# A change to a kernel

A Trainium2 kernel in Tile for eight cores. Each change is traced through the code before it is run; then its result is given, and at the end why.

## The reference

~~~python
import numpy as np
import jax
import jax.numpy as jnp
def _softmax(x, axis=-1):
    return jax.nn.softmax(x, axis=axis)
def _gelu(x):
    return jax.nn.gelu(x, approximate=True)
def _silu(x):
    return jax.nn.silu(x)
def _sigmoid(x):
    return jax.nn.sigmoid(x)
def _layernorm(x, axis=-1, eps=1e-05):
    m = jnp.mean(x, axis=axis, keepdims=True)
    v = jnp.var(x, axis=axis, keepdims=True)
    return (x - m) / jnp.sqrt(v + eps)
def _scatter_add(tgt, idx, src, axis=0):
    return tgt.at[idx].add(src)
def _segment_sum(src, seg, n):
    return jax.ops.segment_sum(src, seg, n)
kernel_name = 'mk_seq_postln_d1_jaxref_r8_bf8921'
def setup_float32(seed: int=0):
    np.random.seed(seed)
    _w = jnp.asarray
    def _L0_attn_setup():
        import jax, jax.numpy as jnp
        import numpy as np
        DIM = 128
        HEADS = 16
        DIM_HEAD = 64
        key = jax.random.key(0)
        ks = jax.random.split(key, 6)
        inner = HEADS * DIM_HEAD
        s = lambda fan_in: 1.0 / np.sqrt(fan_in)
        return {'x': jax.random.normal(ks[0], (4, 512, DIM), dtype=jnp.float32), 'W_qkv': jax.random.normal(ks[1], (DIM, inner * 3), dtype=jnp.float32) * s(DIM), 'W_f': jax.random.normal(ks[2], (DIM_HEAD, DIM_HEAD), dtype=jnp.float32) * s(DIM_HEAD), 'b_f': jax.random.normal(ks[3], (DIM_HEAD,), dtype=jnp.float32) * 0.01, 'W_out': jax.random.normal(ks[4], (inner, DIM), dtype=jnp.float32) * s(inner), 'b_out': jax.random.normal(ks[5], (DIM,), dtype=jnp.float32) * 0.01}
    _L0_attn_in = _L0_attn_setup()
    def _L0_ffn_setup():
        import jax, jax.numpy as jnp
        import numpy as np
        NUM_EXPERTS = 8
        TOP_K = 2
        key = jax.random.key(0)
        ks = jax.random.split(key, 6)
        B, S, D, F = (2, 256, 128, 512)
        E = NUM_EXPERTS
        sd = 1.0 / np.sqrt(D)
        sf = 1.0 / np.sqrt(F)
        return {'x': jax.random.normal(ks[0], (B, S, D), dtype=jnp.float32), 'gate_w': jax.random.normal(ks[1], (E, D), dtype=jnp.float32) * sd, 'w1': jax.random.uniform(ks[2], (F, E, D), dtype=jnp.float32, minval=-sd, maxval=sd), 'b1': jax.random.uniform(ks[3], (E, F), dtype=jnp.float32, minval=-sd, maxval=sd), 'w2': jax.random.uniform(ks[4], (D, E, F), dtype=jnp.float32, minval=-sf, maxval=sf), 'b2': jax.random.uniform(ks[5], (E, D), dtype=jnp.float32, minval=-sf, maxval=sf)}
    _L0_ffn_in = _L0_ffn_setup()
    _d = {'L0_attn_x': _L0_attn_in['x'], 'L0_attn_W_qkv': _L0_attn_in['W_qkv'], 'L0_attn_W_f': _L0_attn_in['W_f'], 'L0_attn_b_f': _L0_attn_in['b_f'], 'L0_attn_W_out': _L0_attn_in['W_out'], 'L0_attn_b_out': _L0_attn_in['b_out'], 'L0_ffn_gate_w': _L0_ffn_in['gate_w'], 'L0_ffn_w1': _L0_ffn_in['w1'], 'L0_ffn_b1': _L0_ffn_in['b1'], 'L0_ffn_w2': _L0_ffn_in['w2'], 'L0_ffn_b2': _L0_ffn_in['b2']}
    _x0 = _d['L0_attn_x']
    _d['L0_attn_x'] = jax.random.normal(jax.random.fold_in(jax.random.key(0), 1), (8, 512, 128), dtype=_x0.dtype)
    del _x0
    return _d
def reference_float32(L0_attn_x, L0_attn_W_qkv, L0_attn_W_f, L0_attn_b_f, L0_attn_W_out, L0_attn_b_out, L0_ffn_gate_w, L0_ffn_w1, L0_ffn_b1, L0_ffn_w2, L0_ffn_b2):
    def _L0_attn_ref(x, W_qkv, W_f, b_f, W_out, b_out):
        import jax, jax.numpy as jnp
        import numpy as np
        DIM = 128
        HEADS = 16
        DIM_HEAD = 64
        B, N, C = x.shape
        H, D = (HEADS, DIM_HEAD)
        qkv = x @ W_qkv
        q, k, v = jnp.split(qkv, 3, axis=-1)
        reshape = lambda t: t.reshape(B, N, H, D).transpose(0, 2, 1, 3)
        q, k, v = (reshape(q), reshape(k), reshape(v))
        fmap = lambda t: jax.nn.relu(t @ W_f + b_f)
        q = fmap(q)
        k = fmap(k)
        kv = jnp.einsum('bhnd,bhne->bhde', k, v)
        out = jnp.einsum('bhnd,bhde->bhne', q, kv)
        k_sum = k.sum(axis=2)
        normalizer = jnp.einsum('bhnd,bhd->bhn', q, k_sum)
        out = out / (normalizer[..., None] + 1e-06)
        out = out.transpose(0, 2, 1, 3).reshape(B, N, H * D)
        return out @ W_out + b_out
    def _L0_ffn_ref(x, gate_w, w1, b1, w2, b2):
        import jax, jax.numpy as jnp
        import numpy as np
        NUM_EXPERTS = 8
        TOP_K = 2
        logits = jnp.einsum('bsd,ed->bse', x, gate_w)
        probs = jax.nn.softmax(logits, axis=-1)
        topk_probs, topk_idx = jax.lax.top_k(probs, TOP_K)
        oh = jax.nn.one_hot(topk_idx, NUM_EXPERTS, dtype=x.dtype)
        h = jnp.einsum('bsd,fed,bske->bskf', x, w1, oh)
        h = h + jnp.take(b1, topk_idx, axis=0)
        h = jax.nn.gelu(h)
        y = jnp.einsum('bskf,def,bske->bskd', h, w2, oh)
        y = y + jnp.take(b2, topk_idx, axis=0)
        out = jnp.sum(y * topk_probs[..., None], axis=-2)
        return out
    x = L0_attn_x
    x = _layernorm(x + _L0_attn_ref(x, L0_attn_W_qkv, L0_attn_W_f, L0_attn_b_f, L0_attn_W_out, L0_attn_b_out), axis=-1)
    x = _layernorm(x + _L0_ffn_ref(x, L0_ffn_gate_w, L0_ffn_w1, L0_ffn_b1, L0_ffn_w2, L0_ffn_b2), axis=-1)
    return x
_drawn_inputs = setup_float32
def setup_float32(seed=0):
    import zlib
    import numpy as np
    out = dict(_drawn_inputs(seed))
    spreads = {}
    factors = {'L0_attn_b_f': 8.0, 'L0_attn_b_out': 4.464, 'L0_ffn_b1': 7.025, 'L0_ffn_b2': 4.959}
    for name, (base, spread) in spreads.items():
        noise = np.random.default_rng([zlib.crc32(name.encode()), seed]).standard_normal(out[name].shape)
        drawn = base * np.exp(spread * noise) if base else spread * noise
        out[name] = jnp.asarray(drawn.astype(out[name].dtype))
    for name, factor in factors.items():
        out[name] = (out[name] * factor).astype(out[name].dtype)
    return out
def setup_inputs():
    return {k: jnp.asarray(v).astype(jnp.bfloat16) for k, v in setup_float32(0).items()}
def reference(**inputs):
    out = reference_float32(**{k: v.astype(jnp.float32) for k, v in inputs.items()})
    return jax.tree.map(lambda v: v.astype(jnp.bfloat16), out)
~~~

## The kernel

This version passes the check below.

~~~python
import concourse.bass as bass
from concourse import mybir
from concourse.masks import make_identity
from collections import deque
from contextlib import ExitStack
F32 = mybir.dt.float32
BF = mybir.dt.bfloat16
A = mybir.ActivationFunctionType
ALU = mybir.AluOpType
AX = mybir.AxisListType
def input_shard_spec():
    return {"L0_attn_x": (("core_a", "core_b", "hbm"), None, None)}
def kernel(tc, ins, outs):
    nc = tc.nc
    x = ins["L0_attn_x"]
    wqkv = ins["L0_attn_W_qkv"]
    wf = ins["L0_attn_W_f"]
    bfv = ins["L0_attn_b_f"]
    wo = ins["L0_attn_W_out"]
    bo = ins["L0_attn_b_out"]
    gw = ins["L0_ffn_gate_w"]
    w1 = ins["L0_ffn_w1"]
    b1 = ins["L0_ffn_b1"]
    w2 = ins["L0_ffn_w2"]
    b2 = ins["L0_ffn_b2"]
    out = outs[0]
    ET = mybir.EngineType
    with ExitStack() as st:
        cp = st.enter_context(tc.sbuf_pool(name="const", bufs=1))
        wk = st.enter_context(tc.sbuf_pool(name="work", bufs=3))
        sm = st.enter_context(tc.sbuf_pool(name="small", bufs=2))
        pa = st.enter_context(tc.psum_pool(name="pa", bufs=2))
        pb = st.enter_context(tc.psum_pool(name="pb", bufs=4))
        def C(shape, dt, name):
            return cp.tile(shape, dt, name=name)
        def PA():
            return pa.tile([128, 1024], F32, name="pat", tag="a")
        def PB():
            return pb.tile([128, 512], F32, name="pbt", tag="b")
        xtm = C([128, 4, 128], BF, "xtm")
        xT = C([128, 4, 128], BF, "xT")
        wqkT = C([128, 16, 128], BF, "wqkT")
        wf2 = C([128, 64], BF, "wf2")
        w1n = C([128, 4, 8, 128], BF, "w1n")
        w1s = C([128, 8, 4, 128], BF, "w1s")
        wv = C([128, 1024], BF, "wv")
        wos = C([128, 8, 128], BF, "wos")
        w2T = C([128, 32, 128], BF, "w2T")
        w1T = C([128, 4096], BF, "w1T")
        brep = C([128, 128], BF, "brep")
        nb = C([128, 64], BF, "nb")
        bcol = C([128, 1], F32, "bcol")
        b512 = C([128, 1], F32, "b512")
        borep = C([128, 128], BF, "borep")
        b2p = C([128, 128], BF, "b2p")
        bgp = C([128, 128], BF, "bgp")
        bgs = C([128, 128], BF, "bgs")
        gwT = C([128, 8], BF, "gwT")
        cst = C([128, 128], BF, "cst")
        ones = C([128, 1], BF, "ones")
        ident = C([128, 128], BF, "ident")
        warm = C([128, 8], F32, "warm")
        wrm = C([128, 128], BF, "wrm")
        sel = C([128, 2], F32, "sel")
        mh = C([128, 4], F32, "mh")
        rec = C([128, 64], BF, "rec")
        xs1 = C([128, 128], F32, "xs1")
        xs2 = C([128, 128], F32, "xs2")
        xsum = C([128, 128], BF, "xsum")
        kvT = C([128, 8, 128], BF, "kvT")
        x1m = C([128, 4, 129], BF, "x1m")
        gatep = C([128, 4, 128], BF, "gatep")
        wqf = C([128, 2048], BF, "wqf")
        kp = C([128, 4, 1024], BF, "kp")
        qp = C([128, 8, 512], BF, "qp")
        qs = C([128, 8, 512], BF, "qs")
        Kd = C([128, 8, 2], BF, "Kd")
        gt = C([128, 1024], BF, "gt")
        rn = C([128, 64], F32, "rn")
        M = C([128, 8, 128], BF, "M")
        x1T = C([128, 4, 128], BF, "x1T")
        acc = C([128, 4, 128], F32, "acc")
        accb = C([128, 4, 128], F32, "accb")
        gate = C([128, 4, 8], F32, "gate")
        of = C([128, 4, 128], BF, "of")
        every = [C([128, 8, 128], BF, f"every{h}") for h in range(4)]
        ms = st.enter_context(ExitStack())
        ms.enter_context(tc.manual_schedule(engines={ET.PE, ET.Activation, ET.DVE, ET.Pool, ET.SP}))
        nc.sync.dma_start(out=wqkT[:, 8:16, :], in_=wqkv[:, 1024:2048], transpose=True)
        nc.scalar.dma_start(out=wf2[:], in_=wf[:, :].unsqueeze(0).broadcast_to([2, 64, 64]))
        nc.scalar.dma_start(out=xtm[:], in_=x[0].rearrange("(p t) c -> p t c", t=4))
        nc.vector.memset(warm[:], 0.0)
        nc.scalar.activation(warm[:], warm[:], A.Gelu_apprx_tanh)
        nc.vector.memset(wrm[:], 0.0)
        nc.vector.memset(cst[:], 1.0 / 128)
        nc.vector.memset(ones[:], 1.0)
        nc.vector.memset(bgp[:], 0.0)
        nc.vector.memset(bgs[:], 0.0)
        nc.vector.memset(b2p[:], 0.0)
        nc.gpsimd.dma_start(out=brep[:], in_=bfv[:].unsqueeze(0).unsqueeze(0).broadcast_to([128, 2, 64]))
        make_identity(nc, ident[:])
        nc.gpsimd.dma_start(out=bgp[0:32, :], in_=b1[:, :].rearrange("e (t f) -> (e t) f", f=128))
        nc.gpsimd.dma_start(out=bgp[32:40, :], in_=gw[:, :])
        nc.gpsimd.dma_start(out=borep[:], in_=bo[:].unsqueeze(0).broadcast_to([128, 128]))
        nc.gpsimd.dma_start(out=b2p[0:8, :], in_=b2[:, :])
        nc.sync.dma_start(out=wqkT[:, 0:8, :], in_=wqkv[:, 0:1024], transpose=True)
        w1r = w1[:, :, :].rearrange("(t p) e d -> p t e d", p=128)
        for h in range(2):
            nc.sync.dma_start(out=w1n[:, :, 4 * h:4 * h + 4, :], in_=w1r[:, :, 4 * h:4 * h + 4, :])
        nc.sync.dma_start(out=wv[:], in_=wqkv[:, 2048:3072])
        nc.sync.dma_start(out=wos[:], in_=wo[:, :].rearrange("(j p) c -> p j c", p=128))
        nc.vector.memset(sel[:], 0.0)
        nc.vector.memset(sel[0:64, 0:1], 1.0)
        nc.vector.memset(sel[64:128, 1:2], 1.0)
        nc.vector.memset(mh[:], -0.5)
        nc.vector.memset(kvT[:], 0.0)
        nc.vector.memset(x1m[:], 1.0)
        nc.vector.memset(gatep[:], 0.0)
        nc.gpsimd.tensor_tensor(xs1[:], xtm[:, 0], xtm[:, 1], ALU.add)
        nc.gpsimd.tensor_tensor(xs2[:], xtm[:, 2], xtm[:, 3], ALU.add)
        nc.gpsimd.tensor_tensor(xsum[:], xs1[:], xs2[:], ALU.add)
        pw = PB()
        for i in range(24):
            nc.tensor.matmul(pw[:, 0:128], wrm[:], wrm[:], start=True, stop=True)
        wqf4 = wqf[:].rearrange("p (g j r d) -> p g r j d", g=2, r=2, d=64)
        def fold(g, dst):
            for b in range(8):
                for r in range(2):
                    rs = slice(64 * r, 64 * r + 64)
                    nc.tensor.matmul(dst[r][:, b * 64:(b + 1) * 64], wqkT[rs, g * 8 + b, :], wf2[rs, :], start=True, stop=True)
        pfk = [PB(), PB()]
        fold(1, pfk)
        pxt = pb.tile([128, 4, 128], BF, name="pxt", tag="b")
        for t in range(4):
            nc.tensor.transpose(pxt[:, t], xtm[:, t], ident[:])
        pfk4 = [p[:].rearrange("p (j d) -> p j d", j=8) for p in pfk]
        nc.scalar.activation(wqf4[:, 1, 0, 0:4], pfk4[0][:, 0:4], A.Copy)
        nc.scalar.activation(wqf4[:, 1, 0, 4:8], pfk4[0][:, 4:8], A.Copy)
        nc.vector.tensor_copy(wqf4[:, 1, 1, 0:4], pfk4[1][:, 0:4])
        nc.vector.tensor_copy(xT[:], pxt[:])
        nc.vector.tensor_copy(wqf4[:, 1, 1, 4:8], pfk4[1][:, 4:8])
        xT2 = xT[:].rearrange("p t n -> p (t n)")
        nc.vector.tensor_scalar(nb[:], brep[:, 0:64], -1.0, None, ALU.mult)
        pbc = PB()
        nc.tensor.matmul(pbc[:, 0:1], brep[:], cst[:, 0:1], start=True, stop=True)
        nc.vector.tensor_copy(bcol[:], pbc[:, 0:1])
        pfq = PA()
        fold(0, [pfq[:, 0:512], pfq[:, 512:1024]])
        pfq4 = pfq[:].rearrange("p (r j d) -> p r j d", r=2, d=64)
        for hj in range(2):
            nc.scalar.activation(wqf4[:, 0, :, 4 * hj:4 * hj + 4], pfq4[:, :, 4 * hj:4 * hj + 4], A.Copy)
        nc.vector.tensor_copy(bgs[0:32, :], bgp[0:32, :])
        nc.vector.tensor_scalar(bgs[32:40, 1:128], bgp[32:40, 0:127], bgp[32:40, 127:128], None, ALU.subtract)
        nb8 = nb[:].unsqueeze(1).broadcast_to([128, 8, 64])
        def ksum(t):
            for j in range(8):
                nc.tensor.matmul(pks[:, 4 * j + t:4 * j + t + 1], kp[:, t, j * 128:(j + 1) * 128], ones[:], start=True, stop=True)
        def GT(t, gs=(0, 1)):
            for g in gs:
                nc.tensor.matmul(pG[g][:, 0:512], xtm[:, t], kp[:, t, g * 512:(g + 1) * 512], start=False, stop=(t == 3))
        def kq_k(i):
            t, g = divmod(i, 2)
            pk = PB()
            nc.tensor.matmul(pk[:], xT[:, t], wqf[:, 1024 + g * 512:1024 + (g + 1) * 512], start=True, stop=True)
            nc.vector.tensor_tensor(
                kp[:, t, g * 512:(g + 1) * 512].rearrange("p (h d) -> p h d", h=8),
                pk[:].rearrange("p (h d) -> p h d", h=8), nb8, ALU.max)
        def kq_q(j):
            pq = PB()
            nc.tensor.matmul(pq[:], wqf[:, j * 128:(j + 1) * 128], xT2, start=True, stop=True)
            nc.scalar.activation(qp[:, j], pq[:], A.Relu, bias=bcol[:, 0:1])
        kq_k(0)
        kq_k(1)
        kq_q(0)
        pbg = pa.tile([128, 128], BF, name="pbg", tag="a")
        nc.tensor.transpose(pbg[:], bgs[:], ident[:])
        nc.vector.tensor_copy(w1s[:, :, :, 0:1].rearrange("p e t o -> p (e t o)"), pbg[:, 0:32])
        nc.vector.tensor_copy(gwT[:], pbg[:, 32:40])
        pG = [PA(), PA()]
        pks = pG[1][:, 512:544]
        kq_k(2)
        kq_q(1)
        for g in range(2):
            nc.tensor.matmul(pG[g][:, 0:512].rearrange("p (h d) -> p h d", h=8), xsum[:],
                             brep[:, 0:64].unsqueeze(1).broadcast_to([128, 8, 64]), start=True, stop=False)
        for i in range(3, 8):
            kq_k(i)
            kq_q(i - 1)
            if i == 4:
                ksum(0)
        kq_q(7)
        w2f = w2[:, :, :].rearrange("d e f -> d (e f)")
        for q in range(4):
            e0_, e1_ = 2 * q, 2 * q + 2
            nc.gpsimd.tensor_tensor(
                w1s[:, e0_:e1_, :, 1:128].rearrange("p e t d -> p t e d"),
                w1n[:, :, e0_:e1_, 0:127],
                w1n[:, :, e0_:e1_, 127:128].broadcast_to([128, 4, 2, 127]),
                ALU.subtract,
            )
            nc.sync.dma_start(
                out=w1T[:, q * 1024:(q + 1) * 1024].rearrange("p (b f) -> p b f", f=128),
                in_=w1s[:, e0_:e1_].rearrange("p e t d -> p (e t d)"),
                transpose=True,
            )
            if q < 2:
                nc.sync.dma_start(out=w2T[:, q * 16:(q + 1) * 16, :], in_=w2f[:, q * 2048:(q + 1) * 2048], transpose=True)
        ksum(1)
        ksum(2)
        ksum(3)
        nc.vector.tensor_scalar(b512[:], bcol[:], 512.0, None, ALU.mult)
        ks1 = C([128, 8], F32, "ks1")
        nc.vector.reduce_sum(ks1[:], pks.rearrange("p (j t) -> p j t", t=4), axis=AX.X)
        nc.vector.scalar_tensor_tensor(
            Kd[:], ks1[:].unsqueeze(2).broadcast_to([128, 8, 2]), b512[:, 0:1],
            sel[:].unsqueeze(1).broadcast_to([128, 8, 2]), ALU.add, ALU.mult)
        for g in range(2):
            for t in range(4):
                GT(t, (g,))
            if g == 0:
                nc.scalar.activation(gt[:, 0:512], pG[0][:, 0:512], A.Copy)
            else:
                nc.vector.tensor_copy(gt[:, 512:1024], pG[1][:, 0:512])
        pkv = {}
        def kv_mm(g):
            pkv[g] = PB()
            for j in range(4):
                jj = 4 * g + j
                nc.tensor.matmul(pkv[g][:, j * 128:(j + 1) * 128], wv[:, jj * 128:(jj + 1) * 128], gt[:, jj * 128:(jj + 1) * 128], start=True, stop=True)
        def kv_ev(g):
            p3 = pkv[g][:].rearrange("p (j d) -> p j d", j=4)
            sl = slice(4 * g, 4 * g + 4)
            nc.scalar.activation(kvT[0:64, sl, 0:64], p3[0:64, :, 0:64], A.Copy)
            nc.scalar.activation(kvT[64:128, sl, 64:128], p3[64:128, :, 64:128], A.Copy)
        kv_mm(0)
        kv_ev(0)
        pn = PB()
        pn3 = pn[:, 0:64].rearrange("p (t h) -> p t h", t=4)
        for t in range(4):
            for j in range(8):
                nc.tensor.matmul(pn3[:, t, 2 * j:2 * j + 2], qp[:, j, t * 128:(t + 1) * 128], Kd[:, j], start=True, stop=True)
        nc.vector.tensor_scalar_add(rn[:], pn[:, 0:64], 1e-6)
        with nc.allow_low_precision(reason="bf16 matmul operand"):
            nc.vector.reciprocal(rec[:, 0:16], rn[:, 0:16])
            nc.vector.reciprocal(rec[:, 16:64], rn[:, 16:64])
        Mf = M[:].rearrange("p j c -> p (j c)")
        def M_mm(g):
            p = PB()
            for j in range(4):
                jj = 4 * g + j
                nc.tensor.matmul(p[:, j * 128:(j + 1) * 128], kvT[:, jj], wos[:, jj], start=True, stop=True)
            nc.scalar.activation(Mf[:, g * 512:(g + 1) * 512], p[:], A.Copy)
        pf = [None] * 4
        def bcast(t):
            p = pb.tile([128, 8, 128], BF, name="pbcst", tag="b")
            for j in range(8):
                for r in range(2):
                    c = t * 16 + 2 * j + r
                    nc.tensor.transpose(p[64 * r:64 * r + 64, j], rec[:, c:c + 1].broadcast_to([128, 64]), ident[:])
            tok = slice(t * 128, (t + 1) * 128)
            return lambda: nc.vector.tensor_tensor(qs[:, :, tok], qp[:, :, tok], p[:], ALU.mult)
        def final(t):
            p = PA() if t < 2 else PB()
            o = p[:, 0:128]
            pf[t] = o
            nc.tensor.matmul(o, xT[:, t], ident[:], start=True, stop=False)
            nc.tensor.matmul(o, cst[:], borep[:], start=False, stop=False)
            for j in range(8):
                nc.tensor.matmul(o, qs[:, j, t * 128:(t + 1) * 128], M[:, j], start=False, stop=(j == 7))
        mvs = {}
        def bn(key, src):
            bst = sm.tile([128, 6], F32, name="bst")
            nc.vector.bn_stats(bst[:], src)
            mvs[key] = bst
        def agg(key):
            bst = mvs.pop(key)
            mv = sm.tile([128, 2], F32, name="mv")
            ve = sm.tile([128, 1], F32, name="ve")
            rstd = sm.tile([128, 1], F32, name="rstd")
            nc.vector.bn_aggr(mv[:], bst[:])
            nc.vector.tensor_scalar_add(ve[:], mv[:, 1:2], 1e-5)
            nc.gpsimd.tensor_tensor(rstd[:], ve[:], mh[:, 0:1], ALU.pow)
            mvs[key] = (mv, rstd)
        def stats(key, src):
            bn(key, src)
            agg(key)
        def apply1(t):
            mv, rstd = mvs.pop(("a", t))
            nc.vector.tensor_scalar(x1m[:, t, 1:129], pf[t], mv[:, 0:1], rstd[:, 0:1], ALU.subtract, ALU.mult)
        def tr(t):
            pt = pb.tile([128, 128], BF, name="pt", tag="b")
            nc.tensor.transpose(pt[:], x1m[:, t, 0:128], ident[:])
            nc.vector.tensor_copy(x1T[:, t], pt[:])
        kv_mm(1)
        kv_ev(1)
        M_mm(0)
        m0 = bcast(0)
        M_mm(1)
        m0()
        m1 = bcast(1)
        final(0)
        m1()
        m2 = bcast(2)
        bn(("a", 0), pf[0])
        final(1)
        agg(("a", 0))
        m2()
        m3 = bcast(3)
        bn(("a", 1), pf[1])
        apply1(0)
        tr(0)
        agg(("a", 1))
        m3()
        rt = {}
        def logits(hf):
            rt[hf] = pl = PB()
            for tt in range(2):
                nc.tensor.matmul(pl[:, tt * 8:(tt + 1) * 8], x1T[:, 2 * hf + tt], gwT[:], start=True, stop=True)
        def router(hf):
            ts = slice(2 * hf, 2 * hf + 2)
            S = [128, 2, 8]
            mx, z, mk, th, den, dr, ex = (sm.tile(S, F32, name=n) for n in ("mx", "z", "mk", "th", "den", "dr", "ex"))
            sme = sm.tile([128, 2], F32, name="sme")
            smr = sm.tile([128, 2], F32, name="smr")
            pl3 = rt[hf][:, 0:16].rearrange("p (t e) -> p t e", t=2)
            def s0():
                for tt in range(2):
                    nc.vector.max(mx[:, tt], pl3[:, tt])
            def s1():
                nc.vector.tensor_tensor(z[:], pl3, mx[:, :, 0:1].broadcast_to(S), ALU.subtract)
                nc.vector.tensor_tensor(mk[:], pl3, mx[:, :, 1:2].broadcast_to(S), ALU.is_ge)
                nc.scalar.activation(th[:], z[:], A.Tanh, scale=0.5)
            def s2():
                nc.vector.tensor_scalar(den[:], th[:], -1.0, 1.0, ALU.mult, ALU.add)
            def s3():
                nc.vector.reciprocal(dr[:], den[:])
            def s4():
                nc.vector.scalar_tensor_tensor(ex[:], th[:], 1.0, dr[:], ALU.add, ALU.mult)
            def s5():
                nc.vector.reduce_sum(sme[:], ex[:], axis=AX.X)
            def s6():
                nc.vector.reciprocal(smr[:], sme[:])
            def s7():
                for tt in range(2):
                    nc.vector.scalar_tensor_tensor(gate[:, 2 * hf + tt], ex[:, tt], smr[:, tt:tt + 1], mk[:, tt], ALU.mult, ALU.mult)
                nc.gpsimd.tensor_copy(gatep[:, ts, 0:8], gate[:, ts])
            return [s0, s1, s2, s3, s4, s5, s6, s7]
        gTs = C([128, 4, 128], BF, "gTs")
        b2s = {}
        pgts = {}
        def b2T(hf):
            pgts[hf] = pgt = pb.tile([128, 2, 128], BF, name="pgt", tag="b")
            for tt in range(2):
                nc.tensor.transpose(pgt[:, tt], gatep[:, 2 * hf + tt], ident[:])
        def b2C(hf):
            nc.vector.tensor_copy(gTs[:, 2 * hf:2 * hf + 2], pgts.pop(hf)[:])
        def b2M(t):
            b2s[t] = PB()
            nc.tensor.matmul(b2s[t][:, 0:128], gTs[:, t], b2p[:], start=True, stop=True)
            if t:
                nc.scalar.activation(accb[:, t], b2s.pop(t)[:, 0:128], A.Copy)
        outv = out[:, :, :].rearrange("b (p t) c -> p b t c", t=4)
        hs_, hTs, ys = {}, {}, {}
        def H(s):
            t, ep = divmod(s, 4)
            p = PA()
            for r in range(2):
                for ft in range(4):
                    i = (2 * ep + r) * 4 + ft
                    nc.tensor.matmul(p[:, (r * 4 + ft) * 128:(r * 4 + ft + 1) * 128], w1T[:, i * 128:(i + 1) * 128], x1T[:, t], start=True, stop=True)
            hs_[s] = p
        def G(s):
            hT = wk.tile([128, 8, 128], BF, name="hT")
            nc.scalar.activation(hT[:].rearrange("p f n -> p (f n)"), hs_.pop(s)[:], A.Gelu_apprx_tanh)
            hTs[s] = hT
        def Y(s):
            t, ep = divmod(s, 4)
            hT = hTs.pop(s)
            y = PB()
            ys[s] = [y[:, 0:128], y[:, 128:256] if s < 15 else PB()[:, 0:128]]
            for r in range(2):
                for ft in range(4):
                    nc.tensor.matmul(ys[s][r], hT[:, r * 4 + ft, :], w2T[:, (2 * ep + r) * 4 + ft, :], start=(ft == 0), stop=(ft == 3))
        fill = deque()
        def filler():
            for _ in range(2 if len(fill) > 4 else 1):
                if fill:
                    fill.popleft()()
        def AC(s):
            t, ep = divmod(s, 4)
            y = ys.pop(s)
            for r in range(2):
                e = 2 * ep + r
                a_ = (acc, accb)[r][:, t]
                if e == 1 and t == 0:
                    nc.vector.tensor_scalar(a_, y[r], gate[:, t, e:e + 1], None, ALU.mult)
                else:
                    in1 = x1m[:, t, 1:129] if e == 0 else a_
                    nc.vector.scalar_tensor_tensor(a_, y[r], gate[:, t, e:e + 1], in1, ALU.mult, ALU.add)
                filler()
        def ln2_steps(t):
            key = ("b", t)
            st_ = {}
            def add():
                nc.vector.tensor_tensor(acc[:, t], acc[:, t], accb[:, t], ALU.add)
            def ag():
                bst = mvs[key]
                st_["mv"] = mv = sm.tile([128, 2], F32, name="mv")
                nc.vector.bn_aggr(mv[:], bst[:])
            def pw_():
                mv = st_["mv"]
                ve = sm.tile([128, 1], F32, name="ve")
                rstd = sm.tile([128, 1], F32, name="rstd")
                nc.vector.tensor_scalar_add(ve[:], mv[:, 1:2], 1e-5)
                nc.gpsimd.tensor_tensor(rstd[:], ve[:], mh[:, 0:1], ALU.pow)
                mvs[key] = (mv, rstd)
            def ap():
                LN2(t)
                send(t)
            skip = [lambda: None] * (2 if t < 3 else 0)
            return [add, lambda: bn(key, acc[:, t]), ag, pw_] + skip + [ap]
        def LN2(t):
            mv, rstd = mvs.pop(("b", t))
            nc.vector.tensor_scalar(of[:, t], acc[:, t], mv[:, 0:1], rstd[:, 0:1], ALU.subtract, ALU.mult)
        H(0)
        G(0)
        final(2)
        apply1(1)
        tr(1)
        H(1)
        G(1)
        logits(0)
        final(3)
        r0 = router(0)
        r0[0]()
        r0[1]()
        bn(("a", 2), pf[2])
        agg(("a", 2))
        r0[2]()
        bn(("a", 3), pf[3])
        r0[3]()
        agg(("a", 3))
        r0[4]()
        r0[5]()
        apply1(2)
        r0[6]()
        apply1(3)
        r0[7]()
        H(2)
        G(2)
        Y(0)
        AC(0)
        H(3)
        G(3)
        Y(1)
        AC(1)
        tr(2)
        H(4)
        G(4)
        Y(2)
        AC(2)
        tr(3)
        b2T(0)
        b2C(0)
        H(5)
        G(5)
        Y(3)
        b2M(1)
        logits(1)
        fill.extend(router(1))
        AC(3)
        cc = st.enter_context(tc.collective(replica_groups=[list(range(8))], shared_outs=[ev[:] for ev in every], sems=4))
        def send(t):
            inc = cc.remote_dma_broadcast_einops(every[t][:], of[:, t], remote_sem=cc.sems[t], repeat="R p f -> S p R f")
            cc.wait_inc(cc.sems[t], inc, acquire=[every[t][:]])
            nc.sync.dma_start(out=outv[:, :, t, :], in_=every[t][:])
        def b2add0():
            nc.vector.tensor_tensor(accb[:, 0], accb[:, 0], b2s.pop(0)[:, 0:128], ALU.add)
        for s in range(4, 16):
            if s + 2 < 16:
                H(s + 2)
                G(s + 2)
            if s == 4:
                b2M(0)
                fill.appendleft(b2add0)
            if s == 6:
                b2T(1)
                fill.appendleft(lambda: b2C(1))
            Y(s)
            if s in (7, 11):
                b2M(s // 4 + 1)
            if s == 15:
                fill.clear()
            AC(s)
            if s == 4:
                fill.extend(ln2_steps(0))
            if s in (7, 11):
                fill.extend(ln2_steps(s // 4))
        for f in ln2_steps(3):
            f()
~~~

## The check

Each version is built for the chip and then run in the instruction-level simulator with its race detector on. The run must end, and the outputs must be finite and agree with the reference within bounds. A version can fail by a data race, a semaphore race, a deadlock, NaN or inf, wrong values, a read of memory that it has not written, or a refusal by the build. The simulator fills memory that was never written with NaN and refuses most reads of bytes that still belong to an earlier tile. Tile gives a tile its slot at its first write; tiles of one tag take their slots in the order in which the code first writes them, while other ready work may be reordered; a deadlock over slots is found when the kernel is built. The race detector takes semaphore waits and drains, with what follows from them, as order. Queue order serves between TensorE's matmuls and transposes, except in the row-tile case below; on another engine it does not order a compute instruction's write after an earlier compute instruction's read, whatever the distance. It also counts as data races, when nothing orders them, two engines on one PSUM bank and 32-partition quadrant, reads included; two matmuls from different row tiles of one tiling mode into one bank and quadrant; and two Pool instructions in which different Q7 cores both read or both write the same 16 partitions, the cores being counted from each operand's start partition. A wait on an engine's compute instruction covers its earlier compute instructions. Most reads of SBUF or PSUM bytes last written under another tensor's name are refused, padding included.

## Change 1, to the kernel above

~~~diff
--- before.py
+++ after.py
@@ -83,12 +83,13 @@
         accb = C([128, 4, 128], F32, "accb")
         gate = C([128, 4, 8], F32, "gate")
         of = C([128, 4, 128], BF, "of")
-        every = [C([128, 8, 128], BF, f"every{h}") for h in range(4)]
+        every = [C([128, 8, 128], BF, f"every{h}") for h in range(3)]
+        every.append(C([64, 8, 2, 128], BF, "every3"))
         ms = st.enter_context(ExitStack())
         ms.enter_context(tc.manual_schedule(engines={ET.PE, ET.Activation, ET.DVE, ET.Pool, ET.SP}))
         nc.sync.dma_start(out=wqkT[:, 8:16, :], in_=wqkv[:, 1024:2048], transpose=True)
         nc.scalar.dma_start(out=wf2[:], in_=wf[:, :].unsqueeze(0).broadcast_to([2, 64, 64]))
-        nc.scalar.dma_start(out=xtm[:], in_=x[0].rearrange("(p t) c -> p t c", t=4))
+        nc.scalar.dma_start(out=xtm[:, 0:3], in_=x[0, 0:384].rearrange("(p t) c -> p t c", t=3))
         nc.vector.memset(warm[:], 0.0)
         nc.scalar.activation(warm[:], warm[:], A.Gelu_apprx_tanh)
         nc.vector.memset(wrm[:], 0.0)
@@ -98,6 +99,7 @@
         nc.vector.memset(bgs[:], 0.0)
         nc.vector.memset(b2p[:], 0.0)
         nc.gpsimd.dma_start(out=brep[:], in_=bfv[:].unsqueeze(0).unsqueeze(0).broadcast_to([128, 2, 64]))
+        nc.gpsimd.dma_start(out=xtm[:, 3], in_=x[0, 384:512].rearrange("(q r) c -> r q c", r=2))
         make_identity(nc, ident[:])
         nc.gpsimd.dma_start(out=bgp[0:32, :], in_=b1[:, :].rearrange("e (t f) -> (e t) f", f=128))
         nc.gpsimd.dma_start(out=bgp[32:40, :], in_=gw[:, :])
@@ -287,10 +289,15 @@
         def apply1(t):
             mv, rstd = mvs.pop(("a", t))
             nc.vector.tensor_scalar(x1m[:, t, 1:129], pf[t], mv[:, 0:1], rstd[:, 0:1], ALU.subtract, ALU.mult)
+        pts = {}
+        def trP(t):
+            pts[t] = pt = pb.tile([128, 128], BF, name="pt", tag="b")
+            nc.tensor.transpose(pt[:], x1m[:, t, 0:128], ident[:])
+        def trC(t):
+            nc.vector.tensor_copy(x1T[:, t], pts.pop(t)[:])
         def tr(t):
-            pt = pb.tile([128, 128], BF, name="pt", tag="b")
-            nc.tensor.transpose(pt[:], x1m[:, t, 0:128], ident[:])
-            nc.vector.tensor_copy(x1T[:, t], pt[:])
+            trP(t)
+            trC(t)
         kv_mm(1)
         kv_ev(1)
         M_mm(0)
@@ -357,9 +364,10 @@
         def b2M(t):
             b2s[t] = PB()
             nc.tensor.matmul(b2s[t][:, 0:128], gTs[:, t], b2p[:], start=True, stop=True)
-            if t:
+            if t % 2:
                 nc.scalar.activation(accb[:, t], b2s.pop(t)[:, 0:128], A.Copy)
-        outv = out[:, :, :].rearrange("b (p t) c -> p b t c", t=4)
+        outv = out[:, 0:384, :].rearrange("b (p t) c -> p b t c", t=3)
+        outl = out[:, 384:512, :].rearrange("b (q r) c -> q b (r c)", r=2)
         hs_, hTs, ys = {}, {}, {}
         def H(s):
             t, ep = divmod(s, 4)
@@ -392,7 +400,7 @@
             for r in range(2):
                 e = 2 * ep + r
                 a_ = (acc, accb)[r][:, t]
-                if e == 1 and t == 0:
+                if e == 1 and t % 2 == 0:
                     nc.vector.tensor_scalar(a_, y[r], gate[:, t, e:e + 1], None, ALU.mult)
                 else:
                     in1 = x1m[:, t, 1:129] if e == 0 else a_
@@ -454,45 +462,56 @@
         G(3)
         Y(1)
         AC(1)
-        tr(2)
         H(4)
         G(4)
         Y(2)
         AC(2)
-        tr(3)
+        trP(2)
         b2T(0)
-        b2C(0)
+        fill.extend([lambda: trC(2), lambda: b2C(0)])
         H(5)
         G(5)
         Y(3)
-        b2M(1)
-        logits(1)
-        fill.extend(router(1))
         AC(3)
         cc = st.enter_context(tc.collective(replica_groups=[list(range(8))], shared_outs=[ev[:] for ev in every], sems=4))
         def send(t):
+            if t == 3:
+                inc = 0
+                for r in range(2):
+                    inc += cc.remote_dma_broadcast_einops(every[3][:, :, r], of[64 * r:64 * r + 64, 3], remote_sem=cc.sems[3], repeat="R p f -> S p R f")
+                cc.wait_inc(cc.sems[3], inc, acquire=[every[3][:]])
+                nc.sync.dma_start(out=outl, in_=every[3][:].rearrange("q b r c -> q b (r c)"))
+                return
             inc = cc.remote_dma_broadcast_einops(every[t][:], of[:, t], remote_sem=cc.sems[t], repeat="R p f -> S p R f")
             cc.wait_inc(cc.sems[t], inc, acquire=[every[t][:]])
             nc.sync.dma_start(out=outv[:, :, t, :], in_=every[t][:])
-        def b2add0():
-            nc.vector.tensor_tensor(accb[:, 0], accb[:, 0], b2s.pop(0)[:, 0:128], ALU.add)
+        def b2add(t):
+            nc.vector.tensor_tensor(accb[:, t], accb[:, t], b2s.pop(t)[:, 0:128], ALU.add)
         for s in range(4, 16):
             if s + 2 < 16:
                 H(s + 2)
                 G(s + 2)
             if s == 4:
+                b2M(1)
+                trP(3)
+                fill.append(lambda: trC(3))
+            if s == 5:
                 b2M(0)
-                fill.appendleft(b2add0)
-            if s == 6:
+                fill.append(lambda: b2add(0))
+                logits(1)
+                fill.extend(router(1))
+            if s == 8:
                 b2T(1)
                 fill.appendleft(lambda: b2C(1))
             Y(s)
-            if s in (7, 11):
-                b2M(s // 4 + 1)
+            if s in (10, 11):
+                b2M(s - 8)
+            if s == 10:
+                fill.append(lambda: b2add(2))
             if s == 15:
                 fill.clear()
             AC(s)
-            if s == 4:
+            if s == 5:
                 fill.extend(ln2_steps(0))
             if s in (7, 11):
                 fill.extend(ln2_steps(s // 4))
~~~

### Trace

1. Hunks in order.
 - `every`: three `[128, 8, 128]` tiles plus `every3` of `[64, 8, 2, 128]`; bytes per partition for the fourth go from 2048 to 4096.
 - `xtm[:, 0:3]` loads rows 0..383 on the scalar queue; `xtm[:, 3]` loads rows 384..511 on the gpsimd queue.
 - `tr` splits into `trP` (PSUM tag "b") and `trC`.
 - `b2M` copies to `accb` only for odd t; `outv` covers 384 rows, `outl` the other 128.
 - `AC` starts `accb` by a plain multiply for t = 0 and 2.
 - The prologue and loop move `trP`, `b2T`, `b2M`, `logits(1)`, the router, `b2add` and `ln2_steps(0)`.
 - `send(3)` issues two broadcasts on `cc.sems[3]`.

2. Token mapping, rows 0..383. Partition p, slot t holds row 3p+t. `outv` uses `"b (p t) c -> p b t c", t=3`, so slot t goes back to row 3p+t. Slots 0, 1, 2 are consistent.

3. Token mapping, slot 3. The input view `"(q r) c -> r q c"` with r=2 has shape [2, 64, 128]; walked in order it puts row 384+2q+r on partition 64r+q. Does the unequal rank against `[128, 128]` build? The kept line that loads `wf2[:]` ([128, 64]) from a [2, 64, 64] view pairs shapes the same way, on another queue. Both sides count 16384 elements. The SBUF side steps partitions in its leading dim as written.

4. Return path of slot 3. `send(3)` moves `of[64 * r:64 * r + 64, 3]` into `every[3][:, :, r]`, so partition q, slot r holds source partition 64r+q, which is row 384+2q+r. `outl` is `"b (q r) c -> q b (r c)"`, row 384+2q+r at (q, r). The shapes are [64, 8, 256] on both sides. The values land correctly. Attention sums (`xsum`, `ksum`, `GT`) run over all tokens, so a permutation does not change them.

5. Who writes `every3` before its read? For each r, the destination is [64, 8, 128]; r = 0 and 1 together cover all 2048 elements per partition. The wait takes the summed `inc` with `acquire=[every[3][:]]`, after both broadcasts are issued. Could a partial arrival pass it? The Trainium skill's page on DMA warns that a shared semaphore gives false early passes for intermediate counts, but here the wait is for the total of both, and nothing else increments `cc.sems[3]`. The full sum can be met only when both have landed from all senders. The body of `remote_dma_broadcast_einops` is not printed; whether it accepts a source at partition 64 for a destination at 0 cannot be read off these lines.

6. Fill queue, by hand. `filler` runs after each r, popping 2 if more than 4 remain.
 - AC(3): [trC2, b2C0], one each; empty.
 - s=4: `b2M(1)` reads `gTs[:, 1]`, written by b2C0. AC(4) pops trC3 at r=0.
 - s=5: `b2add(0)` and eight router steps make 9. `logits(1)` reads `x1T[:, 2]` and `x1T[:, 3]`, both copied. AC(5) pops b2add0, s0, s1, s2; five remain, then seven LN steps make 12.
 - AC(6): s3, s4, s5, s6; 8 remain.
 - AC(7): s7, add0, bn0, ag0; 4 remain, then 11.
 - s=8: `b2T(1)` reads `gatep` slots 2 and 3, written in s7. b2C1 goes first, 12. AC(8) uses `gate[:, 2]`, already written; it pops b2C1, pw0, skip, skip.
 - AC(9): ap0, add1, bn1, ag1; 4 remain.

7. Remaining trips.
 - s=10: `b2M(2)` reads `gTs[:, 2]` from b2C1. Queue becomes 5: pw1, skip popped, then skip; 2 remain.
 - AC(11): ap1 at r=0, b2add2 at r=1, after the final expert write to `accb[:, 2]`; then seven steps for t=2.
 - AC(12): add2, bn2, then with 5 left ag2, pw2; 3 remain.
 - AC(13): two skips. AC(14): ap2. At s=15 `fill.clear()` meets an empty queue, so no `send` is lost. `ln2_steps(3)` follows.

8. Are any sums missing or premature? `accb[:, 0]` gets `b2` in AC(5), and add0 runs in AC(7). For t=2 the first write at e=1 is the plain multiply, and `b2` comes once by `b2add(2)`. For t=1 and 3 `b2M` copies to `accb` at s=4 and s=11, before AC(4) and AC(12) read it as `in1`. Each expert bias is counted exactly once.

9. Readiness of `x1T`. H(8) is emitted at s=6, after trC2 in AC(3). H(12) is at s=10, after trC3 in AC(4). `trP(2)` and `trP(3)` follow `apply1(2)` and `apply1(3)`. No read is before its write.

10. Tag "b", four slots. First writes run: f2, pt1, L0, f3, Y0, Y1, Y2, P2, G0, Y3, B1, P3, Y4, B0, L1, Y5, Y6, Y7, G1, Y8, Y9, B2, Y10, B3, Y11, Y12. The question is whether any tile needs a slot whose last reader is emitted later. Counted four back, as an upper bound: P3 needs P2 (trC2, AC(3)); Y4 needs G0 (b2C0, AC(3)); Y5 needs P3 (trC3, AC(4)); Y7 needs B0 (b2add0, AC(5)); G1 needs L1 (s1, AC(5)); Y10 needs G1 (b2C1, AC(8)); Y12 needs B2 (b2add2, AC(11)). All readers precede. The last two tiles of Y(15) need Y11 and Y12, read in AC(11) and AC(12). Every wait points backwards in the code, so no cycle arises.

11. Other pools. Tag "a": H(s+2) needs G(s), already issued. `hT` holds three: before Y(4) live tiles are 4, 5, 6. In `sm`, the second `mv` comes in AC(9), while `mv` of t=0 is last read by ap0 in that same trip, earlier; two slots suffice.

12. Engine rules. `b2add` has one PSUM input and one SBUF input on VectorE, writing fp32 SBUF. `trC` copies PSUM to SBUF. No GpSimd instruction touches PSUM. The transpose writes BF like its input. Each live "b" tile has its own 2 KiB bank, so deferred DVE reads do not share a bank with the following matmuls, and bank reuse goes through the slot release.

13. Crossbar transposes beside remote writes: the Trainium skill's hang page says to keep them apart. The first send moves later, from ap0 formerly queued after AC(4) to AC(9), and w1T feeds H from H(0) on; no transpose is added.

14. Weighing. Values, slots and queue order all close. The riskiest access is the pair of half broadcasts into `every[3][:, :, r]`; `cc.wait_inc(cc.sems[3], inc, acquire=[every[3][:]])` with the summed `inc` closes its order, and the residue is an unseen builder rule on partition offsets or strided destinations. The forecast is a pass.

Verdict before the run: it passes the check (chance of passing: 77 in 100).

### Result

The version passed the check.

## Why change 1 passed

A near version gave wrong values:

~~~text
AssertionError: relative error 4.019510e-02 > 2e-2
assert 0.04019509866423319 < 0.02
~~~

From that version to this one:

~~~diff
--- before.py
+++ after.py
@@ -91,5 +91,4 @@
         nc.scalar.dma_start(out=wf2[:], in_=wf[:, :].unsqueeze(0).broadcast_to([2, 64, 64]))
         nc.scalar.dma_start(out=xtm[:, 0:3], in_=x[0, 0:384].rearrange("(p t) c -> p t c", t=3))
-        nc.scalar.dma_start(out=xtm[:, 3], in_=x[0, 384:512].rearrange("(q r) c -> r q c", r=2))
         nc.vector.memset(warm[:], 0.0)
         nc.scalar.activation(warm[:], warm[:], A.Gelu_apprx_tanh)
@@ -101,4 +100,5 @@
         nc.vector.memset(b2p[:], 0.0)
         nc.gpsimd.dma_start(out=brep[:], in_=bfv[:].unsqueeze(0).unsqueeze(0).broadcast_to([128, 2, 64]))
+        nc.gpsimd.dma_start(out=xtm[:, 3], in_=x[0, 384:512].rearrange("(q r) c -> r q c", r=2))
         make_identity(nc, ident[:])
         nc.gpsimd.dma_start(out=bgp[0:32, :], in_=b1[:, :].rearrange("e (t f) -> (e t) f", f=128))
@@ -365,5 +365,5 @@
             b2s[t] = PB()
             nc.tensor.matmul(b2s[t][:, 0:128], gTs[:, t], b2p[:], start=True, stop=True)
-            if t:
+            if t % 2:
                 nc.scalar.activation(accb[:, t], b2s.pop(t)[:, 0:128], A.Copy)
         outv = out[:, 0:384, :].rearrange("b (p t) c -> p b t c", t=3)
@@ -401,5 +401,5 @@
                 e = 2 * ep + r
                 a_ = (acc, accb)[r][:, t]
-                if e == 1 and t == 0:
+                if e == 1 and t % 2 == 0:
                     nc.vector.tensor_scalar(a_, y[r], gate[:, t, e:e + 1], None, ALU.mult)
                 else:
@@ -486,6 +486,6 @@
             cc.wait_inc(cc.sems[t], inc, acquire=[every[t][:]])
             nc.sync.dma_start(out=outv[:, :, t, :], in_=every[t][:])
-        def b2add0():
-            nc.vector.tensor_tensor(accb[:, 0], accb[:, 0], b2s.pop(0)[:, 0:128], ALU.add)
+        def b2add(t):
+            nc.vector.tensor_tensor(accb[:, t], accb[:, t], b2s.pop(t)[:, 0:128], ALU.add)
         for s in range(4, 16):
             if s + 2 < 16:
@@ -498,13 +498,15 @@
             if s == 5:
                 b2M(0)
-                fill.append(b2add0)
+                fill.append(lambda: b2add(0))
                 logits(1)
                 fill.extend(router(1))
-            if s == 7:
+            if s == 8:
                 b2T(1)
                 fill.appendleft(lambda: b2C(1))
             Y(s)
-            if s in (8, 11):
-                b2M({8: 2, 11: 3}[s])
+            if s in (10, 11):
+                b2M(s - 8)
+            if s == 10:
+                fill.append(lambda: b2add(2))
             if s == 15:
                 fill.clear()
~~~

The easiest place to break is the order of `b2T(1)` and the last router step. That step runs `nc.gpsimd.tensor_copy(gatep[:, ts, 0:8], gate[:, ts])`; `b2T(1)` transposes `gatep` slots 2 and 3. Tile takes dependencies from code order, so a transpose written earlier legally reads the zeros of `nc.vector.memset(gatep[:], 0.0)`.

In the passing version the queue holds 9 entries at s=5. AC(5) pops four (`b2add(0)`, s0 to s2), AC(6) four (s3 to s6), and AC(7) begins with s7. `if s == 8:` puts `b2T(1)` after that.

The near version has `if s == 7:`. There `b2T(1)` is written before AC(7), and `b2C(1)` goes to the front of the queue, ahead of s7. `gTs` for slots 2 and 3 becomes zero, so `b2M(2)` and `b2M(3)` add no expert output bias for half the tokens. That is finite and ordered, hence no race report but "relative error 4.019510e-02 > 2e-2". The expert gates themselves are ready, since AC(8) follows s7. The load's queue and the route of t=2's bias also differ, but by the code each leaves the values equal. The rule comes from the code and Tile's access tracking; no run isolated this line.

On a chip. No chip run of this version is shown, and a pass in the simulator leaves that open.

The trace in hindsight. The forecast was right. Step 6 decided it: its queue count puts s7 in AC(7), ahead of `b2T(1)` at s=8, and it recounts correctly.

Step 10 is false in part. "Y9, B2, Y10, B3, Y11, Y12" should be Y9, Y10, B2, Y11, B3, Y12, since `Y(s)` precedes `b2M(s - 8)`. By that step's four-back count, "Y10 needs G1" should be Y7; "Y12 needs B2" should be Y10; "need Y11 and Y12" should be B3 and Y12. Those readers still come earlier, so its conclusion stands.

Steps 3, 5 and 14 left builder rules open: the unequal-rank load, and half broadcasts from partition 64 into strided destinations. The pass settles both for this check.

To carry over. When work is moved between an unrolled loop and a filler queue, pop the queue by hand and confirm that the producer's step is emitted before each consumer, above all where the buffer was preset to zero and an early read stays finite and ordered.
